# A change to a kernel

A Trainium2 kernel in Tile for eight cores. Each change is traced through the code before it is run; then its result is given, and at the end why.

## The inputs

From the reference program:

~~~python
kernel_name = 'mk_adaln_d1_jaxref_r4_66d669'
~~~

The reference program's inputs, by name, type and shape, before any split over the cores:

~~~text
L0_attn_hidden_states: bfloat16 [16, 512, 256]
L0_attn_Wq: bfloat16 [256, 256]
L0_attn_bq: bfloat16 [256]
L0_attn_Wk: bfloat16 [256, 256]
L0_attn_bk: bfloat16 [256]
L0_attn_Wv: bfloat16 [256, 256]
L0_attn_bv: bfloat16 [256]
L0_attn_dist_emb: bfloat16 [511, 16]
L0_attn_Wo: bfloat16 [256, 256]
L0_attn_bo: bfloat16 [256]
L0_attn_ln_gamma: bfloat16 [256]
L0_attn_ln_beta: bfloat16 [256]
L0_ffn_w_router: bfloat16 [8, 256]
L0_ffn_b_router: bfloat16 [8]
L0_ffn_w_experts: bfloat16 [8, 256, 256]
L0_ffn_b_experts: bfloat16 [8, 256]
L0_c: bfloat16 [16, 256]
L0_wmod: bfloat16 [256, 1536]
~~~

## The kernel

This version passes the check below. Parts that the changes do not touch are left out, as marked.

~~~python
from contextlib import ExitStack
import concourse.bass as bass
from concourse import mybir
from concourse.kernels.custom_comms.mesh import tile_mesh_allgather_device
BF = mybir.dt.bfloat16
F32 = mybir.dt.float32
ALU = mybir.AluOpType
ACTF = mybir.ActivationFunctionType
AX = mybir.AxisListType
ET = mybir.EngineType
EXP_SHIFT = -20.0
ZLO, ZHI = 1e-30, 1e30
def input_shard_spec():
    c = ("core_a", "core_b", "hbm")
    return {"L0_attn_hidden_states": (c, None, None), "L0_c": (c, None)}
def ap_of(base, offset, dims):
    return bass.AP(tensor=base.tensor, offset=base.offset + offset, ap=[list(base.ap[0])] + dims)
class Kern:
    def __init__(self, tc, ins, es):
        self.tc, self.nc, self.ins, self.es = tc, tc.nc, ins, es
        self.big = es.enter_context(tc.sbuf_pool(name="big", bufs=1))
        self.cst = es.enter_context(tc.sbuf_pool(name="cst", bufs=1))
        self.dr = es.enter_context(tc.tile_pool(name="dr", bufs=1, space=bass.MemoryType.DRAM))
        self.ps, self.nS = None, 3
    def open_ps(self, name, nS):
        if self.ps is not None:
            self.psc.__exit__(None, None, None)
        self.psc = self.tc.psum_pool(name=name, bufs=1, reuse_waits="tile") if name else None
        self.ps = self.psc.__enter__() if name else None
        self.nS = nS
    def S(self, shape=None, dt=F32):
        return self.ps.tile(shape or [128, 2, 512], dt, tag="S", bufs=self.nS, name="S")
    def B(self, shape=None, dt=F32):
        return self.ps.tile(shape or [128, 512], dt, tag="B", bufs=6, name="B")
    def W(self, shape=None, dt=F32):
        return self.ps.tile(shape or [128, 512], dt, tag="W", bufs=1, name="W")
    def copy(self, eng, out, in_):
        nc = self.nc
        if eng == "a":
            nc.scalar.activation(out=out, in_=in_, func=ACTF.Copy)
        elif eng == "v":
            nc.vector.tensor_copy(out=out, in_=in_)
        else:
            nc.gpsimd.tensor_copy(out=out, in_=in_)
    def bias_copy(self, eng, out, in_, bias):
        nc = self.nc
        if eng == "a":
            nc.scalar.activation(out=out, in_=in_, func=ACTF.Identity, bias=bias, scale=1.0)
        else:
            nc.vector.tensor_scalar(out=out, in0=in_, scalar1=bias, scalar2=None, op0=ALU.add)
    def setup(self):
# ... lines 52 to 55 left out
        ident = cst.tile([128, 128], BF, name="ident")
        nc.gpsimd.memset(ident[:], 1.0)
        nc.gpsimd.affine_select(out=ident[:], in_=ident[:], compare_op=ALU.is_equal, fill=0.0, base=0,
                                pattern=[[-1, 128]], channel_multiplier=1)
        self.ident = ident
        idf = cst.tile([128, 128], F32, name="idf")
        nc.gpsimd.tensor_copy(out=idf[:], in_=ident[:])
        self.idf = idf
        x = early.tile([128, 8, 256], BF, name="x")
        xs = g("attn_hidden_states")
        xv = [xs[b].rearrange("(t p) e -> p t e", p=128) for b in range(2)]
        nc.sync.dma_start(out=x[:, 0:4, :], in_=xv[0])
        c4 = early.tile([4, 128], BF, name="c4")
        nc.scalar.dma_start(out=c4[:], in_=g("c").rearrange("b (k p) -> (b k) p", p=128))
        wmod = early.tile([128, 2, 1536], BF, name="wmod")
        wv = g("wmod").rearrange("(k p) f -> p k f", p=128)
        nc.scalar.preload_act_table_set("natural_log_exp_and_others")
        nc.scalar.dma_start(out=wmod[:, :, 0:512], in_=wv[:, :, 0:512])
        nc.sync.dma_start(out=x[:, 4:8, :], in_=xv[1])
        wr = {}
        for n, q in (("Wk", nc.scalar), ("Wq", nc.sync), ("Wv", nc.sync)):
            wr[n] = early.tile([128, 2, 256], BF, name="w" + n)
        wload = lambda n, q: q.dma_start(out=wr[n][:], in_=g("attn_" + n).rearrange("(k p) f -> p k f", p=128))
        wload("Wk", nc.sync)
        E_sb = early.tile([128, 4, 16], BF, name="E_sb")
        nc.vector.memset(E_sb[:], 0.0)
        brow = early.tile([32, 4, 32], BF, name="brow")
        nc.vector.memset(brow[:, :, 0:16], 0.0)
        nc.vector.memset(brow[:, :, 16:32], 1.0)
        nc.sync.dma_start(out=brow[0:4, :, 0:16], in_=g("attn_bq").rearrange("(q g d) -> q g d", q=4, g=4))
        nc.sync.dma_start(out=brow[4:8, :, 0:16], in_=g("attn_bk").rearrange("(q g d) -> q g d", q=4, g=4))
        de = g("attn_dist_emb")
        nc.sync.dma_start(out=E_sb[:, 0:3, :], in_=de[0:384, :].rearrange("(c p) d -> p c d", p=128))
        nc.sync.dma_start(out=E_sb[0:127, 3, :], in_=de[384:511, :])
        wload("Wq", nc.sync)
        wload("Wv", nc.sync)
        rows = cst.tile([128, 3, 256], BF, name="rows")
        nc.vector.memset(rows[:], 0.0)
        nc.sync.dma_start(out=rows[0:1, 0, :], in_=g("attn_bv")[None, :])
        nc.sync.dma_start(out=rows[0:1, 1, :], in_=g("attn_bo")[None, :])
        nc.sync.dma_start(out=rows[0:1, 2, 0:8], in_=g("ffn_b_router")[None, :])
        self.rows = rows
        nc.sync.dma_start(out=wmod[:, :, 512:1536], in_=wv[:, :, 512:1536])
        gam = cst.tile([128, 2, 256], BF, name="gam")
        nc.sync.dma_start(out=gam[:, 0, :], in_=g("attn_ln_gamma").partition_broadcast(128))
        nc.sync.dma_start(out=gam[:, 1, :], in_=g("attn_ln_beta").partition_broadcast(128))
        self.Wo = cst.tile([128, 2, 256], BF, name="Wo")
        nc.sync.dma_start(out=self.Wo[:], in_=g("attn_Wo").rearrange("(k p) f -> p k f", p=128))
        self.bexp = cst.tile([128, 256], BF, name="bexp")
        nc.vector.memset(self.bexp[:], 0.0)
        nc.sync.dma_start(out=self.bexp[0:8, :], in_=g("ffn_b_experts"))
        wro = early.tile([8, 256], BF, name="wro")
        nc.sync.dma_start(out=wro[:], in_=g("ffn_w_router"))
        ones = cst.tile([128, 128], BF, name="ones")
        nc.vector.memset(ones[:], 0.0)
        nc.vector.memset(ones[0:1, :], 1.0)
        self.ones = ones
        self.zer = cst.tile([128, 272], BF, name="zer")
        nc.vector.memset(self.zer[:], 0.0)
        st = early.tile([128, 8, 6], F32, name="st")
        mv = early.tile([128, 8, 2], F32, name="mv")
        rs = early.tile([128, 8], F32, name="rs")
        nb = early.tile([128, 8], F32, name="nb")
        xn = early.tile([128, 8, 256], F32, name="xn")
        def ln_a(b):
            o = slice(4 * b, 4 * b + 4)
            for t in range(4 * b, 4 * b + 4):
                nc.vector.bn_stats(out=st[:, t, :], in_=x[:, t, :])
            for t in range(4 * b, 4 * b + 4):
                nc.vector.bn_aggr(out=mv[:, t, :], in_=st[:, t, :])
            self.rstd(rs[:, o], mv[:, o, 1], 1e-5)
        def ln_b(b):
            o = slice(4 * b, 4 * b + 4)
            nc.vector.scalar_tensor_tensor(out=nb[:, o], in0=mv[:, o, 0], scalar=-1.0, in1=rs[:, o], op0=ALU.mult, op1=ALU.mult)
            for t in range(4 * b, 4 * b + 4):
                if t % 2:
                    nc.scalar.activation(out=xn[:, t, :], in_=x[:, t, :], func=ACTF.Identity, scale=rs[:, t : t + 1], bias=nb[:, t : t + 1])
                else:
                    nc.vector.tensor_scalar(out=xn[:, t, :], in0=x[:, t, :], scalar1=mv[:, t, 0:1], scalar2=rs[:, t : t + 1],
                                            op0=ALU.subtract, op1=ALU.mult)
# ... lines 136 to 138 left out
        e1 = early.tile([128, 2, 2], F32, name="e1")
        nc.scalar.activation(out=e1[:], in_=cpv, func=ACTF.Exp, scale=-1.0)
        nc.vector.tensor_scalar(out=e1[:], in0=e1[:], scalar1=1.0, scalar2=None, op0=ALU.add)
        nc.vector.reciprocal(out=e1[:], in_=e1[:])
        sT = early.tile([128, 2, 2], BF, name="sT")
        nc.vector.tensor_tensor(out=sT[:], in0=cpv, in1=e1[:], op=ALU.mult)
        modT = cst.tile([128, 12, 2], F32, name="modT")
        self.modT = modT
        def mod(lo, hi, one):
            mp = self.ps.tile([128, 12, 2], F32, tag="C", bufs=1, name="mp")
            for et in range(lo, hi):
                for k in range(2):
                    mm(mp[:, et, :], lhsT=wmod[:, k, et * 128 : (et + 1) * 128], rhs=sT[:, k, :], start=(k == 0), stop=(k == 1))
            nc.vector.tensor_copy(out=modT[:, lo:hi], in_=mp[:, lo:hi])
            nc.vector.tensor_scalar(out=modT[:, one : one + 2, :], in0=modT[:, one : one + 2, :], scalar1=1.0, scalar2=None, op0=ALU.add)
# ... lines 154 to 158 left out
        for n, eng in (("Wk", nc.vector), ("Wq", nc.gpsimd)):
            wp[n] = early.tile([128, 2, 16, 2, 16], BF, name="p" + n)
            for k in range(2):
                eng.tensor_copy(out=wp[n][:, k], in_=wr[n][:, k].rearrange("p (h d) -> p h d", h=16).unsqueeze(2).to_broadcast([128, 16, 2, 16]))
        e4 = early.tile([128, 4, 4, 2, 16], BF, name="e4")
        for r in range(4):
            nc.gpsimd.tensor_copy(out=e4[:, :, r], in_=E_sb[:].unsqueeze(2).to_broadcast([128, 4, 2, 16]))
        bt = self.W([128, 16], BF)
        biasT = early.tile([128, 13], F32, name="biasT")
# ... lines 168 to 170 left out
        Tf = cst.tile([128, 1024], BF, name="Tf")
        T = cst.tile([128, 1024], BF, name="T")
        hm = early.tile([128, 1], F32, name="hmask")
        nc.vector.tensor_scalar(out=hm[:], in0=biasT[:, 8:9], scalar1=-1.0, scalar2=1.0, op0=ALU.mult, op1=ALU.add)
        self.Tf, self.T = Tf, T
        hT = cst.tile([128, 2, 1024], BF, name="hT")
        self.hT = hT
        self.qP = cst.tile([128, 4, 2, 512], BF, name="qP")
        self.kP = cst.tile([128, 4, 2, 512], BF, name="kP")
        def do_hT(b):
            for k in range(2):
                tp = self.B()
                for j in range(4):
                    nc.tensor.transpose(tp[:, j * 128 : (j + 1) * 128], xn[:, 4 * b + j, k * 128 : (k + 1) * 128], idf[:])
                o = hT[:, k, 512 * b : 512 * b + 512]
                if k == 0:
                    nc.vector.tensor_scalar(out=o, in0=tp[:], scalar1=modT[:, 2 + k, b : b + 1],
                                            scalar2=modT[:, k, b : b + 1], op0=ALU.mult, op1=ALU.add)
                else:
                    nc.scalar.activation(out=o, in_=tp[:], func=ACTF.Identity, scale=modT[:, 2 + k, b : b + 1],
                                         bias=modT[:, k, b : b + 1])
        def proj(n, b, h2):
            for hq in (2 * h2, 2 * h2 + 1):
# ... lines 194 to 197 left out
                if n == "Wk":
                    hi = early.tile([128, 512], BF, tag="hi", bufs=3, name="hi")
                    nc.scalar.activation(out=hi[:], in_=p[:], func=ACTF.Identity, scale=biasT[:, 8:9], bias=biasT[:, 9 + hq : 10 + hq])
                    nc.vector.scalar_tensor_tensor(out=self.kP[:, hq, b, :], in0=p[:], scalar=biasT[:, 4 + hq : 5 + hq],
                                                   in1=hi[:], op0=ALU.add, op1=ALU.subtract)
                else:
                    self.bias_copy("av"[hq % 2], self.qP[:, hq, b, :], p[:], biasT[:, hq : hq + 1])
        do_hT(0)
# ... lines 206 to 212 left out
        nc.vector.tensor_copy(out=Tf[:, 256:767], in_=pt[:, 0:511])
        nc.gpsimd.tensor_copy(out=Tf[:, 767:1023], in_=Tf[:, 766:767].to_broadcast([128, 256]))
        proj("Wk", 0, 1)
        do_hT(1)
        proj("Wq", 0, 0)
        proj("Wq", 0, 1)
        nc.gpsimd.tensor_scalar(out=T[:, 0:1023], in0=ap_of(Tf[:], 1022, [[-1, 1023]]), scalar1=hm[:], scalar2=None, op0=ALU.mult)
        proj("Wq", 1, 0)
        proj("Wq", 1, 1)
        Qd = self.early1.tile([128, 32, 4, 32], BF, name="Qd")
# ... lines 223 to 232 left out
        self.V = cst.tile([128, 8, 16, 17], BF, name="V")
        nc.gpsimd.memset(self.V[:, :, :, 16:17], 1.0)
        for t2 in range(0, 8, 2):
            p = self.B([128, 2, 256])
            for tt in range(2):
                t = t2 + tt
                for k in range(2):
                    mm(p[:, tt, :], lhsT=hT[:, k, 128 * t : 128 * t + 128], rhs=wr["Wv"][:, k, :], start=(k == 0), stop=False)
                mm(p[:, tt, :], lhsT=ones[:], rhs=rows[:, 0, :], start=False, stop=True)
            self.copy("va"[t2 // 2 % 2], self.V[:, t2 : t2 + 2, :, 0:16], p[:].rearrange("p t (h d) -> p t h d", h=16))
        wt = self.W([128, 32], BF)
        wrT = cst.tile([128, 2, 8], F32, name="wrT")
# ... lines 245 to 248 left out
        self.wrB = cst.tile([128, 2, 8], BF, name="wrB")
        nc.vector.tensor_copy(out=self.wrB[:], in_=wt[:, 0:16].rearrange("p (k e) -> p k e", k=2))
        mod(6, 10, 8)
        sB = early.tile([128, 2, 2, 128], BF, name="sB")
        nc.gpsimd.tensor_copy(out=sB[:], in_=sT[:].unsqueeze(3).to_broadcast([128, 2, 2, 128]))
        self.GG = cst.tile([128, 2, 3, 256], BF, name="GG")
        sg = cst.tile([128, 2, 256], BF, name="sg")
        for b in range(2):
            gp = self.B([128, 2, 256])
            for q, c0 in enumerate((512, 1280)):
                for k in range(2):
                    mm(gp[:, q, :], lhsT=sB[:, k, b, :], rhs=wmod[:, k, c0 : c0 + 256], start=(k == 0), stop=(k == 1))
            nc.scalar.activation(out=self.GG[:, b, 0:3:2, :], in_=gp[:], func=ACTF.Copy)
        def rest():
            P = nc.gpsimd
            for b in range(2):
                G = self.GG[:, b, 0:3:2, :]
# ... lines 266 to 277 left out
    def d_tile(self, m, gp, eng):
        nc = self.nc
        d = self.S()
        for c in (0, 1, -1, 2, -2, 3, -3):
# ... lines 282 to 284 left out
            for lp in range(2):
# ... lines 286 to 288 left out
                nc.tensor.matmul(ap_of(d[:, lp, :], i0 * 128 + j0 * 32, [[160, n], [1, 32]]),
                                 lhsT=self.T[32 * r : 32 * r + 32, v0 : v0 + 128],
                                 rhs=ap_of(self.Qd[32 * r : 32 * r + 32], j0 * 32 + m, [[32, n], [128, 2], [256, 16]]), start=True, stop=True)
        l0 = 64 * gp + m
        dv = d[:].rearrange("p a (ij b h) -> p b a ij h", b=2, h=16)
        for b in range(2):
            self.copy(eng, ap_of(self.relq[b][:], l0, [[32, 2], [128, 16], [2048, 16]]), dv[:, b])
    def k_unit(self, u, eng):
        nc = self.nc
        b, hq, i, gp = u
        y0 = 0 if i < 2 else 128
        N = 383 if i == 0 else 511
        w0 = 384 - 128 * i + y0
        ks = self.wk.tile([128, 2, 640], BF, tag="ks" + eng, bufs=3, name="ks")
        s = self.S()
        for gg in range(2):
            r = 2 * gp + gg
            nc.tensor.matmul(s[:, gg, 0:N], lhsT=self.kP[32 * r : 32 * r + 32, hq, b, 128 * i : 128 * i + 128],
                             rhs=self.Tf[32 * r : 32 * r + 32, w0 : w0 + N], start=True, stop=True)
        self.copy(eng, ks[:, :, y0 : y0 + N], s[:, :, 0:N])
        if (b, hq) not in self.kds:
            self.kds[b, hq] = self.dr.tile([128, 4, 4, 640], BF, tag="kd%d_%d" % (b, hq), name="kd")
        return u, ks
    def k_half(self, u, gg, ks):
        b, hq, i, gp = u
        y0 = 0 if i < 2 else 128
        N = 383 if i == 0 else 511
        w0 = 384 - 128 * i + y0
        r = 2 * gp + gg
        s = self.W()
        self.nc.tensor.matmul(s[:, 0:N], lhsT=self.kP[32 * r : 32 * r + 32, hq, b, 128 * i : 128 * i + 128],
                              rhs=self.Tf[32 * r : 32 * r + 32, w0 : w0 + N], start=True, stop=True)
        self.copy("v", ks[:, gg, y0 : y0 + N], s[:, 0:N])
    def k_fill(self, u, ks):
        i = u[2]
        if i == 0:
            self.copy("p", ks[:, :, 383:639], ks[:, :, 382:383].to_broadcast([128, 2, 256]))
        elif i == 1:
            self.copy("p", ks[:, :, 511:639], ks[:, :, 510:511].to_broadcast([128, 2, 128]))
        else:
            self.copy("p", ks[:, :, 0:128], ks[:, :, 511:639])
    def k_write(self, u, ks):
        b, hq, i, gp = u
        self.nc.sync.dma_start(out=self.kds[b, hq][:, 2 * gp : 2 * gp + 2, i, 0:639], in_=ks[:, :, 0:639])
    def acc(self, b, hq, i):
        src = self.kds[b, hq][:]
        skew = bass.AP(tensor=src.tensor, offset=src.offset + 640 * i + 127, ap=[[10239, 128], [2560, 4], [1, 512]])
        self.nc.gpsimd.dma_start(out=self.relq[b][:, 4 * hq : 4 * hq + 4, i, :], in_=skew, accum_op=ALU.add)
    def s_qk(self, us, byv=((), ())):
        ss = []
        for (b, hq, i, gp), bv in zip(us, byv):
            for gg in range(2):
                r = 2 * gp + gg
                s = self.ps.tile([128, 512], F32, tag="S1", bufs=6, name="S")
                self.nc.tensor.matmul(s[:], lhsT=self.kP[32 * r : 32 * r + 32, hq, b, 128 * i : 128 * i + 128],
                                      rhs=self.qP[32 * r : 32 * r + 32, hq, b, :], start=True, stop=gg in bv)
                ss.append(s)
        return ss[0:2], ss[2:4]
    def s_unit(self, u, s, byv):
        nc = self.nc
        b, hq, i, gp = u
        pr = self.wk3.tile([128, 2, 512], BF, tag="pr", bufs=4, name="pr") if self.pr0 is None else self.pr0
# ... lines 351 to 360 left out
    def pv(self, u, pr, C):
        nc = self.nc
        b, hq, i, gp = u
        h0 = 4 * hq + 2 * gp
        for gg in range(2):
            for lt in range(4):
                nc.tensor.matmul(C[:, lt, 2 * gp + gg, :], lhsT=pr[:, gg, 128 * lt : 128 * lt + 128],
                                 rhs=self.V[:, 4 * b + i, h0 + gg, :], start=False,
                                 stop=(i == 3 and gp == 1 and gg == 1 and lt == 3))
    def new_C(self):
        C = self.ps.tile([128, 4, 4, 17], F32, tag="C", bufs=1, name="C")
        self.nc.tensor.matmul(C[:].rearrange("p a b c -> p (a b c)"), lhsT=self.zer[:, 0:128], rhs=self.zer[:], start=True, stop=False)
        return C
    def fin(self, b, hq, C):
        nc = self.nc
        z = self.Z[:, b, hq]
        nc.vector.tensor_copy(out=z, in_=C[:, :, :, 16])
        rec = self.rec
        nc.vector.reciprocal(out=rec[:], in_=z)
        o = self.ctxn[:, b, :, hq * 64 : hq * 64 + 64].rearrange("p l (g d) -> p l g d", g=4)
        nc.vector.tensor_tensor(out=o, in0=C[:, :, :, 0:16], in1=rec[:].unsqueeze(3).to_broadcast([128, 4, 4, 16]), op=ALU.mult)
    def rstd(self, out, var, eps):
        nc = self.nc
        nc.vector.tensor_scalar(out=out, in0=var, scalar1=eps, scalar2=None, op0=ALU.add)
        nc.scalar.activation(out=out, in_=out, func=ACTF.Ln)
        nc.scalar.activation(out=out, in_=out, func=ACTF.Exp, scale=-0.5)
    def wt_load(self, e2):
        self.nc.sync.dma_start(out=self.we[:], in_=self.ins["L0_ffn_w_experts"][e2 : e2 + 4].rearrange("e (o p) d -> p e o d", p=128))
    def wt_steps(self, e0, bank, engs):
        for e2 in range(0, 4, 2):
            for k in range(2):
                w = bank([128, 2, 2, 128], BF)
                for e in range(2):
                    for o in range(2):
                        self.nc.tensor.transpose(w[:, e, o, :], self.we[:, e2 + e, o, 128 * k : 128 * k + 128], self.ident[:])
                self.copy(engs[k], self.WT[:, k, e0 + e2 : e0 + e2 + 2, :], w[:].rearrange("p e o c -> p e (o c)"))
                yield
    def wg_steps(self):
        G = self.nc.vector
        for b in (0, 1)[::-1]:
            g = self.GG[:, b, 2, :]
            G.tensor_tensor(out=self.bG[:, b, :], in0=self.bexp[:], in1=g, op=ALU.mult)
            for e in range(8):
                G.tensor_tensor(out=self.WG[b][:, :, e, :], in0=self.WT[:, :, e, :], in1=g.unsqueeze(1).to_broadcast([128, 2, 256]), op=ALU.mult)
                if e % 2 or b:
                    yield
    def tail_pre(self, b, late):
        nc = self.nc
        xr = late.tile([128, 4, 256], BF, tag="xr", bufs=1, name="xr")
        nc.sync.dma_start(out=xr[:], in_=self.ins["L0_attn_hidden_states"][b].rearrange("(t p) e -> p t e", p=128))
        mT = late.tile([128, 512], BF, name="mT%d" % b)
        nc.gpsimd.memset(mT[:], 0.0)
        yield 0, 2
        xg = late.tile([128, 4, 256], F32, name="xg%d" % b)
# ... lines 415 to 419 left out
    def release(self):
        self.wbusy, self.wfree = False, self.now + 1
    def tail(self, b, h, last, late, res):
        nc = self.nc
        V, A, G = nc.vector, nc.scalar, nc.gpsimd
        mm = nc.tensor.matmul
        P = (lambda shape, dt=F32: self.ps.tile(shape, dt, tag="B%d" % h, bufs=2, name="B")) if last else self.W
        xg, mT = self.pre[b]
        sx = "%d" % h
        tl = lambda shape, dt, name, **kw: late.tile(shape, dt, name=name + sx, **kw)
        t0 = 2 * h
        def lock():
            while not last and (self.wbusy or self.now < self.wfree):
                yield None
            self.wbusy = True
        def rstd2(eps):
            if last:
                A.activation(out=rs[:], in_=mv[:, :, 1], func=ACTF.Ln, bias=eps)
            else:
                V.tensor_scalar(out=rs[:], in0=mv[:, :, 1], scalar1=eps, scalar2=None, op0=ALU.add)
                yield 0.3, 1
                A.activation(out=rs[:], in_=rs[:], func=ACTF.Ln)
            A.activation(out=rs[:], in_=rs[:], func=ACTF.Exp, scale=-0.5)
            yield 0, 1
        tok = slice(256 * h, 256 * h + 256)
# ... lines 445 to 450 left out
        x1 = tl([128, 2, 256], F32, "x1")
        yield from lock()
        cp = P([128, 2, 2, 128], BF)
        for t in range(2):
            for k in range(2):
                nc.tensor.transpose(cp[:, k, t, :], self.ctxn[:, b, t0 + t, 128 * k : 128 * k + 128], self.ident[:])
        yield 0, 1
        self.copy("a" if last else "v", cT[:], cp[:])
        self.release()
        yield 0.33, 1
        yield from lock()
        hp = P([128, 2, 256])
        for t in range(2):
            tk = slice(512 * b + 128 * (t0 + t), 512 * b + 128 * (t0 + t) + 128)
            for k in range(2):
                mm(hp[:, t, 128 * k : 128 * k + 128], lhsT=self.hT[:, k, tk], rhs=self.ident[:], start=(k == 0 and t == 0), stop=False)
            mm(hp[:, t, :], lhsT=self.ones[:], rhs=self.rows[:, 1, :], start=False, stop=False)
        for t in range(2):
            for k in range(2):
                mm(hp[:, t, :], lhsT=cT[:, k, t, :], rhs=self.Wo[:, k, :], start=False, stop=(k == 1 and t == 1))
        yield 0, 1
        for t in range(2):
            V.bn_stats(out=st[:, t, :], in_=hp[:, t, :])
            yield 0.33, 0
        for t in range(2):
            V.bn_aggr(out=mv[:, t, :], in_=st[:, t, :])
        yield from rstd2(1e-12)
        for t in range(2):
            V.scalar_tensor_tensor(out=a[:, t, :], in0=hp[:, t, :], scalar=mv[:, t, 0:1], in1=self.GG[:, b, 0, :], op0=ALU.subtract, op1=ALU.mult)
# ... lines 480 to 482 left out
        for t in range(2):
            V.scalar_tensor_tensor(out=x1[:, t, :], in0=a[:, t, :], scalar=rs[:, t : t + 1], in1=xg[:, t0 + t, :], op0=ALU.mult, op1=ALU.add)
            yield 0.4, 0
        for t in range(2):
            V.bn_stats(out=st[:, t, :], in_=x1[:, t, :])
            yield 0.33, 0
        for t in range(2):
            V.bn_aggr(out=mv[:, t, :], in_=st[:, t, :])
        yield from rstd2(1e-5)
        V.scalar_tensor_tensor(out=nb[:], in0=mv[:, :, 0], scalar=-1.0, in1=rs[:], op0=ALU.mult, op1=ALU.mult)
        xn2 = tl([128, 2, 256], F32, "xn2")
        for t in range(2):
            if last:
                A.activation(out=xn2[:, t, :], in_=x1[:, t, :], func=ACTF.Identity, scale=rs[:, t : t + 1], bias=nb[:, t : t + 1])
            else:
                V.tensor_scalar(out=xn2[:, t, :], in0=x1[:, t, :], scalar1=rs[:, t : t + 1], scalar2=nb[:, t : t + 1], op0=ALU.mult, op1=ALU.add)
            yield 0.38, t
        h2F = tl([128, 2, 256], F32, "h2F")
        h2T = tl([128, 2, 256], BF, "h2T")
        yield from lock()
        tp = P([128, 2, 256])
        for k in range(2):
# ... lines 505 to 507 left out
        for k in range(2):
            s1, s2 = self.modT[:, 8 + k, b : b + 1], self.modT[:, 6 + k, b : b + 1]
            if last and k:
                A.activation(out=h2F[:, k, :], in_=tp[:, k, :], func=ACTF.Identity, scale=s1, bias=s2)
            else:
                V.tensor_scalar(out=h2F[:, k, :], in0=tp[:, k, :], scalar1=s1, scalar2=s2, op0=ALU.mult, op1=ALU.add)
            if not last:
# ... lines 515 to 517 left out
        if last:
            for k in range(2):
                A.activation(out=h2T[:, k, :], in_=h2F[:, k, :], func=ACTF.Copy)
        else:
            V.tensor_copy(out=h2T[:], in_=h2F[:])
            h2L = tl([128, 2, 256], BF, "h2L")
            G.tensor_tensor(out=h2L[:], in0=h2F[:], in1=h2T[:], op=ALU.subtract)
            yield 0.33, 1
        yield 0, 1
        yield from lock()
        lp = P([128, 2, 8])
        for t in range(2):
            for k in range(2 if last else 4):
                if last:
                    mm(lp[:, t, :], lhsT=h2F[:, k, 128 * t : 128 * t + 128], rhs=self.wrT[:, k, :], start=(k == 0 and t == 0), stop=False)
                else:
                    mm(lp[:, t, :], lhsT=(h2T, h2L)[k // 2][:, k % 2, 128 * t : 128 * t + 128], rhs=self.wrB[:, k % 2, :], start=(k == 0 and t == 0), stop=False)
            mm(lp[:, t, :], lhsT=self.ones[:], rhs=self.rows[:, 2, 0:8], start=False, stop=(t == 1))
        yield 0, 1
        lg = tl([128, 2, 8], F32, "lg")
# ... lines 538 to 546 left out
        def mask_rows():
            yield from lock()
            kp = P([8, 256], BF)
            for t in range(2):
                nc.tensor.transpose(kp[:, 128 * t : 128 * t + 128], mk[:, t, :], self.ident[:])
            yield 0, 1
            self.copy("a" if last else "v", mT[0:8, tok], kp[:])
            self.release()
        if not last:
            yield from mask_rows()
        mB = tl([128, 8, 256], BF, "mB")
        def hmask(e):
            hm = tl([128, 2, 256], BF, "hm", bufs=8)
            (G if self.split and not last else V).tensor_tensor(out=hm[:], in0=h2T[:], in1=mB[:, e, :].unsqueeze(1).to_broadcast([128, 2, 256]), op=ALU.mult)
            return hm
        if last:
            hms = []
            for eq in range(4):
                mb = P([128, 2, 256])
                for i in range(2):
                    for t in range(2):
                        mm(mb[:, i, 128 * t : 128 * t + 128], lhsT=mk[:, t, 2 * eq + i : 2 * eq + i + 1].to_broadcast([128, 128]), rhs=self.ident[:],
                           start=(i == 0 and t == 0), stop=(i == 1 and t == 1))
                self.copy("a", mB[:, 2 * eq : 2 * eq + 2, :], mb[:])
                for e in range(2 * eq, 2 * eq + 2):
                    hms.append(hmask(e))
            yield from mask_rows()
            res[b, h] = hms, x1
        else:
            md = self.dr.tile([8, 256], BF, name="md" + sx)
            nc.sync.dma_start(out=md[:], in_=mT[0:8, tok])
            yield 0.2, 3
            m0 = md[:]
            nc.sync.dma_start(out=mB[:], in_=bass.AP(tensor=m0.tensor, offset=m0.offset, ap=[[0, 128], [256, 8], [1, 256]]))
            yield 0, 3
            hms = []
            for e in range(8):
                hms.append(hmask(e))
                if e % 2:
                    yield 0, 2
            res[b, h] = hms, x1
    def ffn(self, b, h, ts, late, r, prio=0):
        nc = self.nc
        pr = self.tc.high_priority(prio) if prio else ExitStack()
        pr.__enter__()
        hms, x1 = r
        n = len(ts)
        y = self.ps.tile([128, n, 256], F32, tag="Y", bufs=3, name="y")
        mT = self.pre[b][1]
        for e in range(8):
            for i, t in enumerate(ts):
                for k in range(2):
                    nc.tensor.matmul(y[:, i, :], lhsT=hms[e][:, k, 128 * t : 128 * t + 128], rhs=self.WG[b][:, k, e, :],
                                     start=(e == 0 and k == 0 and i == 0), stop=False)
        for i, t in enumerate(ts):
            nc.tensor.matmul(y[:, i, :], lhsT=mT[:, 256 * h + 128 * t : 256 * h + 128 * t + 128], rhs=self.bG[:, b, :], start=False, stop=(i == n - 1))
        pr.__exit__(None, None, None)
        ob = late.tile([128, 256 * n + 2], BF, name="ob%d%d%d" % (b, h, ts[0]))
        nc.vector.tensor_tensor(out=ob[:, 0 : 256 * n].rearrange("p (t e) -> p t e", t=n), in0=y[:], in1=x1[:, ts[0] : ts[0] + n, :], op=ALU.add)
        return ob
    def z_check(self, late):
        nc = self.nc
        Z = self.Z[:].rearrange("p a b c d -> p (a b c d)")
        ok = late.tile([128, 2, 128], F32, name="zok")
        self.bad = late.tile([128, 2], BF, name="zbad")
        lo = late.tile([128, 1], F32, name="zlo")
        nc.vector.tensor_scalar(out=ok[:, 0, :], in0=Z, scalar1=ZLO, scalar2=None, op0=ALU.is_ge)
        nc.vector.scalar_tensor_tensor(out=ok[:, 1, :], in0=Z, scalar=ZHI, in1=ok[:, 0, :], op0=ALU.is_le, op1=ALU.mult)
        nc.vector.tensor_reduce(out=lo[:], in_=ok[:, 1, :], axis=AX.X, op=ALU.min)
        nc.vector.tensor_scalar(out=self.bad[:], in0=lo[:].to_broadcast([128, 2]), scalar1=-1.0, scalar2=1.0, op0=ALU.mult, op1=ALU.add)
    def build(self, outdst):
        tc, nc = self.tc, self.nc
        self.rec = self.cst.tile([128, 4, 4], F32, name="rec")
        self.Z = self.cst.tile([128, 2, 4, 4, 4], F32, name="Z")
        self.WT = self.cst.tile([128, 2, 8, 256], BF, name="WT")
        self.ctxn = self.cst.tile([128, 2, 4, 256], BF, name="ctxn")
# ... lines 623 to 626 left out
        self.we = wep.__enter__().tile([128, 4, 2, 256], BF, name="we")
        e1 = tc.sbuf_pool(name="early1", bufs=1, side="right")
        self.early1 = e1.__enter__()
        manual = tc.manual_schedule(engines={ET.PE, ET.Activation, ET.DVE, ET.SP, ET.Pool})
        manual.__enter__()
        self.open_ps("ps0", 3)
# ... lines 633 to 641 left out
        self.relq = [p0.tile([128, 16, 4, 512], BF, name="relq0"), p1.tile([128, 16, 4, 512], BF, name="relq1")]
        LR, LP = 7, 2
        NW = 6
        NK, KP = 56, 4
        BYV = lambda n: (1,) if n % 2 and 4 < n < 34 else ()
        self.kds, prs = {}, {}
        self.routed = set()
        self.split = False
        kq = iter(range(64))
        pend = []
        def k_next(eng):
            n = next(kq, None)
            if n is not None:
                pend.append(self.k_unit(units[n], eng))
        def k_flush(most=9):
            for _ in range(min(most, len(pend))):
                kk = pend.pop(0)
                self.k_fill(*kk)
                self.k_write(*kk)
# ... lines 661 to 686 left out
        self.pr0 = self.wk3.tile([128, 2, 512], BF, tag="pr", bufs=4, name="pr")
# ... lines 688 to 690 left out
        state = {"bg": []}
        res, self.pre, self.wbusy, self.wfree, self.now = {}, {}, False, 0, 0
        def do_pv(n):
            b, hq, i, gp = units[n]
            if i == 0 and gp == 0:
                state["C"] = self.new_C()
            self.pv(units[n], prs.pop(n), state["C"])
            if i == 3 and gp == 1:
                self.fin(b, hq, state["C"])
                if hq == 3 and b == 0:
# ... lines 701 to 703 left out
                    self.WG = [self.WT, gp1.tile([128, 2, 8, 256], BF, name="WG")]
                    self.bG = gp1.tile([128, 2, 256], BF, name="bG")
                    state["lt"] = tc.sbuf_pool(name="late", bufs=1, reuse_waits="tile")
                    state["late"] = late = state["lt"].__enter__()
                    state["wg"] = self.wg_steps()
                    def pre():
                        yield from self.tail_pre(0, late)
                        state["bg"] += [[self.tail(0, h, False, late, res), 0] for h in range(2)]
                        yield 0, 12
                        yield from self.tail_pre(1, late)
                    state["bg"].append([pre(), 0])
        def k_bg():
            for m in kq:
                u = units[m]
                ks = self.wk2.tile([128, 2, 640], BF, tag="ks", bufs=4, name="ks")
# ... lines 719 to 723 left out
                if u[:2] not in self.kds:
                    self.kds[u[:2]] = self.dr.tile([128, 4, 4, 640], BF, tag="kd%d_%d" % u[:2], name="kd")
# ... lines 726 to 728 left out
        def bg_step(n, budget):
            self.now = n
            for g in list(state["bg"]):
                while budget > 0 and g[1] <= n:
                    r = next(g[0], self)
                    if r is self:
                        state["bg"].remove(g)
                        break
                    if r is None:
                        break
                    budget -= r[0]
                    g[1] = n + r[1]
                    if r[1]:
                        break
        ss = self.s_qk(units[0:2])
        warm = self.W()
        for n in range(4):
            nc.tensor.matmul(warm[:], lhsT=self.ident[:], rhs=self.hT[:, 0, 0:512], start=True, stop=True)
        for n, u in enumerate(units):
            if n % 2 == 0 and n // 2 + LR < 32:
                self.acc(*seq[n // 2 + LR])
            if n % 4 == 1:
                k_flush(1)
            prs[n] = self.s_unit(u, ss[n % 2], BYV(n))
            if n >= LP:
                do_pv(n - LP)
            if n % 2 and n < 63:
                ss = self.s_qk(units[n + 1 : n + 3], (BYV(n + 1), BYV(n + 2)))
            if n in (6, 8, 10, 12):
                next(wt, None)
            elif n >= 19 and n % 2 and not self.wbusy:
                next(kb, None)
            if n >= 38 and n % 2:
                next(state["wg"], None)
            if n >= 32:
                bg_step(n, 0.9)
        for n in range(64 - LP, 64):
            do_pv(n)
        manual.__exit__(None, None, None)
        wk2.__exit__(None, None, None)
        wk3.__exit__(None, None, None)
        wep.__exit__(None, None, None)
        r1.__exit__(None, None, None)
        lt1 = tc.sbuf_pool(name="late1", bufs=1, side="right", reuse_waits="tile")
        late1 = lt1.__enter__()
        n = 64
        self.split = True
        for _ in state["wg"]:
            pass
        while state["bg"]:
            bg_step(n, 1)
            n += 1
        self.open_ps("ps3", 0)
        out = outdst(late1)
        next(out)
        for h in range(2):
            out.send((0, h, 0, 2, self.ffn(0, h, (0, 1), late1, res[0, h], -4000 - 4000 * h)))
        with tc.high_priority(-4000):
            self.z_check(late1)
        with tc.high_priority(-20000):
            warm = self.ps.tile([128, 512], F32, tag="warm", bufs=1, name="warm")
            for n in range(NW):
                nc.tensor.matmul(warm[:], lhsT=self.ident[:], rhs=res[0, 1][0][7][:].rearrange("p k t -> p (k t)"), start=True, stop=True)
        gens = [self.tail(1, h, True, late1, res) for h in range(2)]
        for h in range(2):
            while (1, h) not in self.routed:
                next(gens[h])
        for h in range(2):
            for _ in gens[h]:
                pass
        for h in range(2):
            flags = self.emit(h, late1, out, res)
        out.close()
        redo = self.z_flag(flags, late1)
        self.open_ps(None, 0)
        state["lt"].__exit__(None, None, None)
        lt1.__exit__(None, None, None)
        with tc.If(redo):
            self.redo(outdst)
        state["gt"].__exit__(None, None, None)
    def emit(self, h, late, out, res):
        for t in range(2):
            ob = self.ffn(1, h, (t,), late, res[1, h])
            if h and t:
                self.nc.gpsimd.tensor_copy(out=ob[:, 256:258], in_=self.bad[:])
            flags = out.send((1, h, t, 1, ob))
        return flags
    def z_flag(self, flags, late):
        nc = self.nc
        fl = late.tile([128, 1], BF, name="fl")
        fi = late.tile([1, 1], mybir.dt.int32, name="fi")
        one = late.tile([128, 1], BF, name="one")
        nc.vector.memset(one[:], 1.0)
        nc.vector.tensor_reduce(out=fl[:], in_=flags, axis=AX.X, op=ALU.max)
        fp = self.ps.tile([1, 1], F32, tag="Y", bufs=3, name="fp")
        nc.tensor.matmul(fp[:], lhsT=fl[:], rhs=one[:], start=True, stop=True)
        nc.vector.tensor_copy(out=fi[:], in_=fp[:])
        return nc.values_load(fi[0:1, 0:1])
    def redo(self, outdst):
        tc, nc = self.tc, self.nc
        with tc.sbuf_pool(name="safe", bufs=1) as sp:
            self.open_ps("ps4", 2)
            for b in range(2):
                for hq in range(4):
                    for g in range(4):
                        self.safe_head(b, hq, g, sp)
            self.open_ps("ps5", 0)
            self.bad = sp.tile([128, 2], BF, name="nobad")
            nc.vector.memset(self.bad[:], 0.0)
            out = outdst(sp)
            next(out)
            res = {}
            for b in range(2):
                for _ in self.tail_pre(b, sp):
                    pass
                for h in range(2):
                    for _ in self.tail(b, h, True, sp, res):
                        pass
                    if b == 0:
                        out.send((0, h, 0, 2, self.ffn(0, h, (0, 1), sp, res[0, h])))
                    else:
                        self.emit(h, sp, out, res)
            out.close()
            self.open_ps(None, 0)
    def skewed(self, lhs, tab, w0, sp, nm):
        nc = self.nc
        ps = self.S()
        pf = ps[:].rearrange("p a b -> p (a b)")
        for c0, c1 in ((0, 512), (512, 639)):
            nc.tensor.matmul(pf[:, c0:c1], lhsT=lhs, rhs=tab[:, w0 + c0 : w0 + c1], start=True, stop=True)
        full = sp.tile([128, 640], BF, tag="full", bufs=3, name="full")
        self.copy("a", full[:, 0:639], pf[:, 0:639])
        fd = self.dr.tile([128, 640], BF, tag="fd", bufs=4, name="fd")
        nc.sync.dma_start(out=fd[:, 0:639], in_=full[:, 0:639])
        src = fd[:]
        o = sp.tile([128, 512], BF, tag=nm, bufs=8, name=nm)
        nc.sync.dma_start(out=o[:], in_=bass.AP(tensor=src.tensor, offset=src.offset + 127, ap=[[639, 128], [1, 512]]))
        return o
    def safe_head(self, b, hq, g, sp):
        nc = self.nc
        mm = nc.tensor.matmul
        rows = slice(32 * g, 32 * g + 32)
        q, k = self.qP[rows, hq, b, :], self.kP[rows, hq, b, :]
        blk = lambda x, i: x[:, 128 * i : 128 * i + 128]
        lk = [self.skewed(blk(k, i), self.Tf[rows, :], 384 - 128 * i, sp, "lks") for i in range(4)]
        lq = [self.skewed(blk(q, i), self.T[rows, :], 384 - 128 * i, sp, "lqs") for i in range(4)]
        h = 4 * hq + g
        for l in range(4):
            s = self.ps.tile([128, 512], F32, tag="X", bufs=2, name="sx")
            mm(s[:], lhsT=blk(q, l), rhs=k, start=True, stop=False)
            mm(s[:], lhsT=self.ident[:], rhs=lq[l][:], start=False, stop=False)
            for i in range(4):
                mm(blk(s, i), lhsT=blk(lk[i], l), rhs=self.ident[:], start=False, stop=(i == 3))
            m = sp.tile([128, 1], F32, tag="m", bufs=2, name="m")
            nc.vector.tensor_reduce(out=m[:], in_=s[:], axis=AX.X, op=ALU.max)
            nc.vector.tensor_scalar(out=m[:], in0=m[:], scalar1=-0.25, scalar2=None, op0=ALU.mult)
            p = sp.tile([128, 512], BF, tag="p", bufs=2, name="p")
            nc.scalar.activation(out=p[:], in_=s[:], func=ACTF.Exp, scale=0.25, bias=m[:])
            pt = self.W([128, 4, 128], BF)
            for i in range(4):
                nc.tensor.transpose(pt[:, i, :], blk(p, i), self.ident[:])
            pT = sp.tile([128, 4, 128], BF, tag="pT", bufs=2, name="pT")
            nc.vector.tensor_copy(out=pT[:], in_=pt[:])
            c = self.ps.tile([128, 17], F32, tag="C", bufs=1, name="cx")
            for i in range(4):
                mm(c[:], lhsT=pT[:, i, :], rhs=self.V[:, 4 * b + i, h, :], start=(i == 0), stop=(i == 3))
            rec = sp.tile([128, 1], F32, tag="rec", bufs=2, name="recx")
            nc.vector.reciprocal(out=rec[:], in_=c[:, 16:17])
            nc.vector.tensor_scalar(out=self.ctxn[:, b, l, 16 * h : 16 * h + 16], in0=c[:, 0:16], scalar1=rec[:], scalar2=None, op0=ALU.mult)
def kernel(tc, ins, outs):
    nc = tc.nc
    with ExitStack() as es:
        kn = Kern(tc, ins, es)
        def outdst(late):
            plan = ((0, 0, 0, 2), (0, 1, 0, 2), (1, 0, 0, 1), (1, 0, 1, 1), (1, 1, 0, 1), (1, 1, 1, 1))
            every = {k: late.tile([128, 8, 256 * k[3] + (2 if k == plan[5] else 0)], BF, name="every%d%d%d" % k[:3]) for k in plan}
            ov = outs[0][:].rearrange("(r b) (t p) e -> b p r t e", b=2, p=128)
            with tc.collective(replica_groups=[list(range(8))], shared_outs=[v[:] for v in every.values()], sems=6) as cc:
                for n in range(6):
                    b, h, t0, nt, ob = yield
                    ev = every[b, h, t0, nt]
                    cc.remote_dma_broadcast_einops(ev[:], ob[:, 0 : ev.shape[2]], remote_sem=cc.sems[n], repeat="R p f -> S p R f")
                    cc.wait_inc(cc.sems[n], 16, acquire=[ev[:]])
                    for t in range(nt):
                        for r in (0, 4):
                            nc.sync.dma_start(out=ov[b, :, r : r + 4, 2 * h + t0 + t], in_=ev[:, r : r + 4, 256 * t : 256 * t + 256])
            yield every[plan[5]][:, :, 256]
        kn.build(outdst)
def dev_kernel(tc, ins, outs):
    nc = tc.nc
    with ExitStack() as es:
        kn = Kern(tc, ins, es)
        def outdst(late):
            for n in range(6):
                b, h, t0, nt, ob = yield
                t = 2 * h + t0
                nc.sync.dma_start(out=outs[0][b, 128 * t : 128 * (t + nt)].rearrange("(t p) e -> p t e", p=128), in_=ob[:, 0 : 256 * nt].rearrange("p (t e) -> p t e", t=nt))
            yield ob[:, 256:257]
        kn.build(outdst)
~~~

## The check

Each version is built for the chip and then run in the instruction-level simulator with its race detector on. The run must end, and the outputs must be finite and agree with the reference within bounds. A version can fail by a data race, a semaphore race, a deadlock, NaN or inf, wrong values, a read of memory that it has not written, or a refusal by the build. The simulator fills memory that was never written with NaN and refuses most reads of bytes that still belong to an earlier tile. Tile gives a tile its slot at its first write; tiles of one tag take their slots in the order in which the code first writes them, while other ready work may be reordered; a deadlock over slots is found when the kernel is built. The race detector takes semaphore waits and drains, with what follows from them, as order. Queue order serves between TensorE's matmuls and transposes, except in the row-tile case below; on another engine it does not order a compute instruction's write after an earlier compute instruction's read, whatever the distance. It also counts as data races, when nothing orders them, two engines on one PSUM bank and 32-partition quadrant, reads included; two matmuls from different row tiles of one tiling mode into one bank and quadrant; and two Pool instructions in which different Q7 cores both read or both write the same 16 partitions, the cores being counted from each operand's start partition. A wait on an engine's compute instruction covers its earlier compute instructions. Most reads of SBUF or PSUM bytes last written under another tensor's name are refused, padding included.

## Change 1, to the kernel above

~~~diff
--- before.py
+++ after.py
@@ -2,6 +2,8 @@
 import concourse.bass as bass
 from concourse import mybir
 from concourse.kernels.custom_comms.mesh import tile_mesh_allgather_device
+from concourse.libnrt import PhysicalAddress
+from concourse.replica_groups import get_dma_mask_from_physical, logical_to_physical_core_id
 BF = mybir.dt.bfloat16
 F32 = mybir.dt.float32
 ALU = mybir.AluOpType
@@ -779,12 +781,15 @@
             bg_step(n, 1)
             n += 1
         self.open_ps("ps3", 0)
-        out = outdst(late1)
+        out = outdst(late1, True)
         next(out)
-        for h in range(2):
-            out.send((0, h, 0, 2, self.ffn(0, h, (0, 1), late1, res[0, h], -4000 - 4000 * h)))
         with tc.high_priority(-4000):
             self.z_check(late1)
+        for h in range(2):
+            ob = self.ffn(0, h, (0, 1), late1, res[0, h], -4000 - 4000 * h)
+            if h:
+                nc.scalar.activation(out=ob[:, 512:514], in_=self.bad[:], func=ACTF.Copy)
+            out.send((0, h, 0, 2, ob))
         with tc.high_priority(-20000):
             warm = self.ps.tile([128, 512], F32, tag="warm", bufs=1, name="warm")
             for n in range(NW):
@@ -809,8 +814,6 @@
     def emit(self, h, late, out, res):
         for t in range(2):
             ob = self.ffn(1, h, (t,), late, res[1, h])
-            if h and t:
-                self.nc.gpsimd.tensor_copy(out=ob[:, 256:258], in_=self.bad[:])
             flags = out.send((1, h, t, 1, ob))
         return flags
     def z_flag(self, flags, late):
@@ -835,7 +838,7 @@
             self.open_ps("ps5", 0)
             self.bad = sp.tile([128, 2], BF, name="nobad")
             nc.vector.memset(self.bad[:], 0.0)
-            out = outdst(sp)
+            out = outdst(sp, False)
             next(out)
             res = {}
             for b in range(2):
@@ -845,7 +848,10 @@
                     for _ in self.tail(b, h, True, sp, res):
                         pass
                     if b == 0:
-                        out.send((0, h, 0, 2, self.ffn(0, h, (0, 1), sp, res[0, h])))
+                        ob = self.ffn(0, h, (0, 1), sp, res[0, h])
+                        if h:
+                            nc.vector.tensor_copy(out=ob[:, 512:514], in_=self.bad[:])
+                        out.send((0, h, 0, 2, ob))
                     else:
                         self.emit(h, sp, out, res)
             out.close()
@@ -899,26 +905,47 @@
     nc = tc.nc
     with ExitStack() as es:
         kn = Kern(tc, ins, es)
-        def outdst(late):
+        def outdst(late, gather):
             plan = ((0, 0, 0, 2), (0, 1, 0, 2), (1, 0, 0, 1), (1, 0, 1, 1), (1, 1, 0, 1), (1, 1, 1, 1))
-            every = {k: late.tile([128, 8, 256 * k[3] + (2 if k == plan[5] else 0)], BF, name="every%d%d%d" % k[:3]) for k in plan}
+            every = {k: late.tile([128, 8, 256 * k[3] + (2 if k == plan[1] else 0)], BF, name="every%d%d%d" % k[:3]) for k in plan}
             ov = outs[0][:].rearrange("(r b) (t p) e -> b p r t e", b=2, p=128)
+            def store(k):
+                b, h, t0, nt = k
+                for t in range(nt):
+                    for r in (0, 4):
+                        nc.sync.dma_start(out=ov[b, :, r : r + 4, 2 * h + t0 + t], in_=every[k][:, r : r + 4, 256 * t : 256 * t + 256])
             with tc.collective(replica_groups=[list(range(8))], shared_outs=[v[:] for v in every.values()], sems=6) as cc:
-                for n in range(6):
+                held = []
+                for n, k in enumerate(plan):
                     b, h, t0, nt, ob = yield
-                    ev = every[b, h, t0, nt]
+                    assert k == (b, h, t0, nt)
+                    if gather and b:
+                        held.append((n, k, ob))
+                        continue
+                    ev = every[k]
                     cc.remote_dma_broadcast_einops(ev[:], ob[:, 0 : ev.shape[2]], remote_sem=cc.sems[n], repeat="R p f -> S p R f")
                     cc.wait_inc(cc.sems[n], 16, acquire=[ev[:]])
-                    for t in range(nt):
-                        for r in (0, 4):
-                            nc.sync.dma_start(out=ov[b, :, r : r + 4, 2 * h + t0 + t], in_=ev[:, r : r + 4, 256 * t : 256 * t + 256])
-            yield every[plan[5]][:, :, 256]
+                    store(k)
+                if gather:
+                    for arm in tc.SwitchCoreId([ET.Pool, ET.SP]):
+                        first = arm.logical - arm.logical % 8
+                        at = [logical_to_physical_core_id(first + x, arm.node_id_4, trn_type="TRN2") for x in range(8)]
+                        rank = arm.logical % 8
+                        dst = PhysicalAddress.from_phys(at[0], node_id=arm.node_id_4)
+                        masks = [get_dma_mask_from_physical(p, at[0]) for p in at]
+                        for n, k, ob in held:
+                            cc.remote_dma(every[k][:, rank, :], ob[:, 0:256], remote_sem=cc.sems[n], pid=dst.pnc, routing_id=dst.rid, dma_engine_mask=masks[rank])
+                        if rank == 0:
+                            for n, k, ob in held:
+                                cc.wait_inc(cc.sems[n], sum(m.bit_count() for m in masks), acquire=[every[k][:]])
+                                store(k)
+            yield every[plan[1]][:, :, 512]
         kn.build(outdst)
 def dev_kernel(tc, ins, outs):
     nc = tc.nc
     with ExitStack() as es:
         kn = Kern(tc, ins, es)
-        def outdst(late):
+        def outdst(late, gather):
             for n in range(6):
                 b, h, t0, nt, ob = yield
                 t = 2 * h + t0
~~~

### Trace

1. The hunks in order.
 - Imports: `PhysicalAddress`, `get_dma_mask_from_physical`, `logical_to_physical_core_id`.
 - `build`: `outdst(late1, True)`. `z_check` moves ahead of both batch-0 `ffn` calls. `ob[:, 512:514]` of the h=1 block is written from `self.bad` by `nc.scalar.activation`.
 - `emit`: the Pool copy into columns 256:258 is gone.
 - `redo`: `outdst(sp, False)`, and a DVE copy of the zero flag into columns 512:514 for h=1.
 - `kernel`: the extra two columns of `every` move from `plan[5]` to `plan[1]`. With `gather`, the four batch-1 blocks are held and later sent to `at[0]` alone. Only `rank == 0` waits and stores. The flags come from `every[plan[1]][:, :, 512]`.
 - `dev_kernel`: one extra argument.

2. Is column 512 within `ob`? `ffn` allocates `[128, 256 * n + 2]`. For ts=(0, 1), n is 2 and the width is 514, so 512:514 are the last two columns. The DVE add writes 0:512 and the ScalarE copy writes 512:514. The broadcast takes `ob[:, 0 : ev.shape[2]]`, which is 514 wide for `plan[1]` and 512 for `plan[0]`. Every byte sent has a writer, and Tile orders these producers before the DMA. For the four last blocks n is 1, the width is 258, and `ob[:, 0:256]` is sent; the two unwritten columns are not sent.

3. Is `self.bad` written before its new reader? `z_check` is now traced first and creates `self.bad` with `lo` broadcast to two columns. `Z` is filled by `fin` for both batches: the last `do_pv` calls run over `range(64 - LP, 64)`, before the manual schedule closes. So `Z` is complete for batch 1 too, although the flag now travels with batch 0. The ScalarE operands are SBUF BF tiles, which are legal. In `redo`, `nobad` is memset before the DVE copy. This closes on the line `nc.vector.memset(self.bad[:], 0.0)`.

4. Space in `every`: `plan[1]` grows by 2 columns of 8 ranks, 32 bytes per partition, and `plan[5]` shrinks by the same. The sum is unchanged apart from padding.

5. The generator protocol. `next(out)` reaches the first `yield`. Sends 0 and 1 have b=0 and take the broadcast. Sends 2 to 5 have b=1 and go to `held` as n = 2, 3, 4, 5. The order from `emit` is (1,0,0,1), (1,0,1,1), (1,1,0,1), (1,1,1,1), which meets the `assert`. On the sixth send the loop ends, the gather block is traced, the collective exits, and the flags are yielded as the result of that send. `emit` returns them for h=1. In the redo path nothing is held and all six broadcast.

6. Do all cores agree on `redo`? The flags are the `[128, 8]` column 512 of a tile that all eight ranks broadcast into, after `cc.wait_inc(cc.sems[1], 16, acquire=[ev[:]])`. Each core reduces the same eight flags, so all enter or skip the second collective together. No hang comes from divergence here.

7. Semaphore counts of the gather. In the broadcast a receiver waits for 16, consistent with two increments from each of eight senders. In the gather, core `rank` sends under `masks[rank]`, and rank 0 waits for `sum(m.bit_count() for m in masks)`, one increment per engine in each sender's mask. The sum uses the same list the senders index, so the counts agree if `remote_dma` posts one increment per engine of its mask. Each n has its own `cc.sems[n]`, so no two blocks fill one count; the Trainium skill's DMA page warns of exactly that sharing. Ranks 1 to 7 neither receive on `sems[2..5]` nor call `cc.wait_inc` on them.

8. Destinations. Rank r writes `every[k][:, r, :]`, a disjoint 256-column band of core 0's tile, for r = 0, 3 or 7 alike. Rank 0 sends to itself through `masks[0]`. `acquire=[every[k][:]]` precedes `store(k)`, so the SP stores on core 0 read landed data. The switch names Pool and SP, matching a store on `nc.sync`; which queue `remote_dma` uses is not printed.

9. Who writes the batch-1 rows of `outs[0]`? Before, every core ran for each n the lines `for r in (0, 4): nc.sync.dma_start(out=ov[b, :, r : r + 4, ...])`, so each of the eight cores filled all 16 batches of its output. After, for b=1 the only store with `gather` true sits under `if rank == 0`.
 - Core 0: 4 blocks × 2 halves, all of b=1 written.
 - Core 3: b=0 receives 8 stores from the two broadcast blocks. b=1 receives none; its arm contains only four `remote_dma` calls.
 - Core 7: the same as core 3.
 Half of `outs[0]` therefore stays unwritten on seven cores.

10. Does another line close that? The redo path passes `gather=False` and would store all of it on all cores, but it runs only under `tc.If(redo)`. The flag is zero when every Z lies in 1e-30 to 1e30, the expected case. Nothing printed copies core 0's output to the others. Could `outs[0]` be one memory shared by the cores? The earlier version had all eight cores write the same addresses with nothing ordering them across cores. That would be eight unordered writers of the same DRAM bytes, so a copy per core is likely. `input_shard_spec` names inputs only; whether all copies or one are compared is not printed.

11. Removed waits: on ranks 1 to 7 the batch-1 `wait_inc` goes, together with its reader, and no remote write lands in those tiles there. Their flags read only `plan[1]`. Outside `dev_kernel`, the removed Pool copy leaves no reader of columns 256:258.

12. Weighing. Flag relocation, widths, generator order and counts close. The remaining fault is deterministic: on seven of eight cores the b=1 half of the output is never stored. With memory prefilled with NaN, comparing those copies finds non-finite values. If only core 0's copy is examined, the version would pass; that is the main doubt, together with the new address and mask calls. The forecast is NaN in the outputs of cores 1 to 7.

Verdict before the run: it produces NaN or inf (chance of passing: 42 in 100).

### Result

The version passed the check.

## Why change 1 passed

A near version read memory that it had not written, or went out of bounds:

~~~text
concourse.bass_interp.WorkerFailure: Worker process crashed during simulation: 2 (exit code 1), 4 (exit code 1), 6 (exit code 1), 7 (exit code 1), 8 (exit code 1)
Worker 2 raised RuntimeError: Attempt to read data for sbuf tensor every100_3511 (id: 247) accessed memory that's potentially conflicting with
- we_112 (line 629, id: 10)
- relq1_461 (line 644, id: 62)
~~~

From that version to this one:

~~~diff
--- before.py
+++ after.py
@@ -928,5 +928,5 @@
                     store(k)
                 if gather:
-                    for arm in tc.SwitchCoreId([ET.Pool]):
+                    for arm in tc.SwitchCoreId([ET.Pool, ET.SP]):
                         first = arm.logical - arm.logical % 8
                         at = [logical_to_physical_core_id(first + x, arm.node_id_4, trn_type="TRN2") for x in range(8)]
@@ -939,6 +939,5 @@
                             for n, k, ob in held:
                                 cc.wait_inc(cc.sems[n], sum(m.bit_count() for m in masks), acquire=[every[k][:]])
-                    for n, k, ob in held:
-                        store(k)
+                                store(k)
             yield every[plan[1]][:, :, 512]
         kn.build(outdst)
~~~

The riskiest place is the reader of the four gathered tiles. Every core holds `every100`, but the gather's `cc.remote_dma(every[k][:, rank, :], ...)` is sent to `at[0]` alone, so ranks 1 to 7 receive nothing in it.

The near version called `store(k)` for every `held` block after the switch, on all cores. A read after the join waits for the largest count announced in any arm, and the join pads the other ranks up to it, so their stores do not hang. On a rank that received nothing, that DMA reads bytes whose last writers were other tiles. Its message says so: worker 2 read `every100_3511`, which conflicted with `we_112` and `relq1_461`. Workers 2, 4, 6, 7 and 8 crashed; that these are ranks other than 0 is likely, since the numbering is not printed. The check's refusal of bytes last written under another name decides that case.

Here `store(k)` stands under `if rank == 0:`, and `ET.SP` joins the switch because the store issues on `nc.sync`. The `wait_inc` here only declares a count, and a dependent inside an arm waits for that arm's count. Rank 0's stores therefore wait through `acquire=[every[k][:]]` for all eight senders' increments.

Ranks 1 to 7 store no batch-1 block unless `redo` runs. Unless `redo` ran, the pass shows that the check does not need those copies; the line that collects the output is not printed.

On a chip. No chip run of this version is shown, and a pass in the simulator leaves that open.

The trace in hindsight. Step 12 went wrong. Step 9 rightly found that the b=1 stores sit under `if rank == 0`, and step 10 said that whether all copies or one are compared "is not printed". Step 12 then took all eight to be compared and forecast NaN. An unstored copy is a fault only if something reads it, and no printed line does.

What the printed code did offer was intent on one receiver: `dst = PhysicalAddress.from_phys(at[0], ...)` and stores for rank 0 only. With a memory-safe path on every rank, mainly the unknown output collection stood against a pass, beside the new address and mask calls. Before the run that supported doubt, not a definite forecast of NaN.

Step 7 speaks of rank 0 waiting; more exactly, `cc.wait_inc` holds no engine, and the `store(k)` reads carry the wait. Step 8 noted that the switch includes SP, and step 11 that the other ranks lose wait and reader together. Neither step named the danger avoided: a store on a rank whose tile nothing fills.

To carry over. When a broadcast becomes a gather to one core, check that every read of the gathered tiles, and the engine that issues it, moves into the receiving core's arm. Missing stores on the other cores are a fault only if their outputs are compared.
